# A change to a kernel

A Trainium2 kernel in raw Bass. Each change is traced through the code before it is run; then its result is given, and at the end why.

## The inputs

From the reference program:

~~~python
kernel_name = 'mk_xattn_ffn_d4_seqx_r4_e49ff5'
~~~

The reference program's inputs, by name, type and shape:

~~~text
x: float32 [8, 256, 256]
ctx_2048: float32 [8, 256, 512]
mask_BxS2_if0: int32 [8, 256]
mask_BxS2_fk1: float32 [8, 256]
L0_xattn_W_in: float32 [256, 256]
L0_xattn_b_in: float32 [256]
L0_xattn_g_res: float32 [256]
L0_xattn_g_init: float32 [512]
L0_ffn_g_info: float32 [12, 2, 256]
L0_ffn_W_qkv: float32 [256, 768]
L0_ffn_W_proj: float32 [256, 256]
L0_ffn_b_proj: float32 [256]
L1_xattn_w_qkv: float32 [768, 256]
L1_xattn_w_proj: float32 [256, 256]
L1_xattn_b_proj: float32 [256]
L1_ffn_router_w: float32 [8, 256]
L1_ffn_w1: float32 [256, 3072]
L1_ffn_w2: float32 [3072, 256]
L2_xattn_Wq: float32 [256, 1024]
L2_xattn_Wkv: float32 [512, 2048]
L2_xattn_null_kv: float32 [2, 64]
L2_xattn_Wout: float32 [1024, 256]
L2_xattn_ln_scale: float32 [256]
L2_xattn_ln_bias: float32 [256]
L2_ffn_k0: bool [512, 1024]
L2_ffn_k1: bool [1024, 1024]
L2_ffn_k2: bool [1024, 256]
L2_ffn_s0: float32 []
L2_ffn_s1: float32 []
L2_ffn_s2: float32 []
L3_xattn_W_src: float32 [512, 512]
L3_xattn_b_src: float32 [512]
L3_xattn_W_tgt: float32 [256, 256]
L3_xattn_b_tgt: float32 [256]
L3_xattn_W_out: float32 [256, 512]
L3_xattn_b_out: float32 [256]
L3_ffn_in_proj_w: float32 [768, 256]
L3_ffn_in_proj_b: float32 [768]
L3_ffn_out_proj_w: float32 [256, 256]
L3_ffn_out_proj_b: float32 [256]
L3_ffn_ln1_g: float32 [256]
L3_ffn_ln1_b: float32 [256]
L3_ffn_ln2_g: float32 [256]
L3_ffn_ln2_b: float32 [256]
L3_ffn_wg: float32 [256, 8]
L3_ffn_w1: float32 [8, 256, 1024]
L3_ffn_b1: float32 [8, 1024]
L3_ffn_w2: float32 [8, 1024, 256]
L3_ffn_b2: float32 [8, 256]
~~~

## The kernel

This version passes the check below. Parts that the changes do not touch are left out, as marked.

~~~python
from contextlib import ExitStack
import math
import numpy as np
import concourse.bass as bass
from concourse import mybir
STAGES = 8
F32 = mybir.dt.float32
BF16 = mybir.dt.bfloat16
F32R = mybir.dt.float32r
I32 = mybir.dt.int32
U32 = mybir.dt.uint32
U8 = mybir.dt.uint8
# ... lines 13 to 16 left out
B, N, D = 8, 256, 256
T = B * N
P = 128
KD = D // P
GT = 512
NG = T // GT
DC = 512
KC = DC // P
# ... lines 25 to 29 left out
def shape_constants():
# ... lines 31 to 54 left out
    at, cols = {}, 0
    for k, v in parts.items():
        at[k] = (cols, v.shape[1])
        cols += v.shape[1]
    return at, np.concatenate([v.astype(np.float32) for v in parts.values()], axis=1)
# ... lines 60 to 73 left out
        def sem(name):
            s = nc.alloc_semaphore(name=name)
            g.used.append(s)
            return s
# ... lines 78 to 82 left out
        g.sb, g.sem = sb, sem
        g.bank = [top.enter_context(nc.psum_tensor(f"bank{i}", [P, 512], F32)) for i in range(8)]
        g.X = sb("X", [P, KD, T])
        g.XN = sb("XN", [P, KD, T])
# ... lines 87 to 89 left out
        g.eps6 = sb("eps6", [P, 1])
        g.ln_cent = sb("ln_cent", [P, NG, KD, GT])
        g.ln_sq = sb("ln_sq", [P, 2, KD, GT])
        g.ln_mean = sb("ln_mean", [P, 4, P])
# ... lines 94 to 127 left out
def hold_pool(g, po):
    return po.tensor_tensor(g.pool_hold[:], g.eps5[:], g.eps6[:], ALU.add)
def start_phase(g):
    nc = g.nc
    loaded = g.sem("start_loaded")
    g.made = made = nc.alloc_semaphore(name="start_made")
    with nc.Block() as block:
        @block.sync
        def _(sp):
            sp.dma_start(g.cst[:], g.A["const"]).then_inc(loaded, 16)
            sp.wait_ge(loaded, 16)
        @block.vector
        def _(v):
            v.memset(g.eps5[:], EPS).then_inc(made, 1)
# ... lines 142 to 149 stand in the diff
    eps = (g.eps5 if eps is None else eps) if rms_gain is None else g.eps_rms
    mean, pick = g.c("mean"), g.c("pick")
    (mean_ready, mean_copied, mean_spread, centred, squared, var_ready, rooted, inverted, inv_spread, scaled, shifted,
# ... lines 153 to 158 stand in the diff
        if prefetch is not None or store is not None:
            @block.sync
            def _(sp):
                if prefetch is not None:
                    prefetch(sp)
                if store is not None:
                    stored = g.sem(f"{tag}_stored")
                    for gi in range(NG):
                        if gi == NG - 1:
                            sp.wait_ge(added_last, KD)
                        else:
                            sp.wait_ge(added, KD * (gi + 1))
                        sp.dma_start(part(feature_rows(store), gi), part(dst, gi)).then_inc(stored, 16)
                    sp.wait_ge(stored, 16 * NG)
        if prepare is not None or resid is not None:
            @block.gpsimd
            def _(po):
                if prepare is not None:
                    prepare(po)
                if resid is not None:
                    last = part(resid, NG - 1)
                    for k in range(KD):
                        po.tensor_scalar(last[:, k], last[:, k], shift[:, k:k + 1], None, ALU.add).then_inc(shift_added, 1)
                    for gi in range(NG - 1):
                        for k in range(KD):
                            po.wait_ge(shifted, KD * gi + k + 1)
                            po.tensor_tensor(part(dst, gi)[:, k], g.ln_cent[:, gi, k], part(resid, gi)[:, k], ALU.add)\
                              .then_inc(added, 1)
                    po.wait_ge(added, KD * (NG - 1))
        @block.tensor
        def _(pe):
            def chunk_sums(bank, c0, of):
                for k in range(KD):
                    for c in range(4):
                        mm = pe.matmul(bank[32 * c:32 * c + 32, c0:c0 + P], mean[:, 0:32], of[:, k, c * P:(c + 1) * P],
                                       start=(k == 0), stop=(k == KD - 1))
                return mm
            def spread(bank, of):
                for c in range(4):
                    mm = pe.matmul(bank[:, c * P:(c + 1) * P], pick[:, c * P:(c + 1) * P], of, start=True, stop=True)
                return mm
            def spread_mean(gi):
                pe.wait_ge(mean_copied, gi + 1)
                if gi >= 2:
                    pe.wait_ge(centred, gi - 1)
                spread(g.bank[gi % 2], g.ln_mean[:, gi]).then_inc(mean_spread, 1)
            def variances(gi):
                pe.wait_ge(squared, gi + 1)
                chunk_sums(g.bank[4 + gi], P, g.ln_sq[:, gi % 2]).then_inc(var_ready, 1)
            def spread_inverse(gi):
                pe.wait_ge(inverted, gi + 1)
                if gi >= 2:
                    pe.wait_ge(scaled, gi - 1)
# ... lines 212 to 221 stand in the diff
            for gi in range(NG):
                if gi + 2 < NG:
                    spread_mean(gi + 2)
                if early is not None:
                    early(pe, gi, scaled, rooted, centred, shifted)
                if gi + 1 < NG:
                    variances(gi + 1)
# ... lines 229 to 234 stand in the diff
                act.wait_ge(centred, gi + 1)
                if gi >= 2:
                    act.wait_ge(var_ready, gi - 1)
                act.activation(g.ln_sq[:, gi % 2], g.ln_cent[:, gi], ACT.Square).then_inc(squared, 1)
            def root(gi):
                act.wait_ge(var_ready, gi + 1)
                act.activation(g.ln_std[:, gi % 2], g.bank[4 + gi][:, P:2 * P], ACT.Sqrt, bias=eps[:]).then_inc(rooted, 1)
            def affine(gi):
                act.wait_ge(scaled, gi + 1)
                for k in range(KD):
                    o = part(dst, gi)[:, k] if resid is None else g.ln_cent[:, gi, k]
                    act.activation(o, g.ln_cent[:, gi, k], ACT.Identity, scale=gain[:, k:k + 1],
                                   bias=shift[:, k:k + 1]).then_inc(shifted, 1)
# ... lines 248 to 255 stand in the diff
                copy_mean(gi)
            for gi in range(NG):
                if gi == 0:
# ... lines 259 to 265 left out
                if aside is not None:
                    aside(act, gi)
                if table is not None and gi == NG - 1:
                    act.wait_ge(table_set, 1)
# ... lines 270 to 275 stand in the diff
                act.wait_ge(shifted, KD * (NG if resid is None else NG - 1))
        @block.vector
        def _(v):
            def centre(gi):
                v.wait_ge(mean_spread, gi + 1)
                v.tensor_tensor(g.ln_cent[:, gi], part(src, gi),
                                g.bank[gi % 2][:].unsqueeze(1).to_broadcast([P, KD, GT]), ALU.subtract).then_inc(centred, 1)
            def invert(gi):
                v.wait_ge(rooted, gi + 1)
# ... lines 285 to 287 left out
            def scale(gi):
                v.wait_ge(inv_spread, gi + 1)
                c, r = g.ln_cent[:, gi], g.bank[2 + gi % 2][:]
                if rms_gain is not None:
                    for k in range(KD):
                        w = v.scalar_tensor_tensor(part(dst, gi)[:, k], c[:, k], rms_gain[:, k:k + 1], r, ALU.mult, ALU.mult)
                elif by_position:
# ... lines 295 to 316 left out
            if resid is not None:
                v.wait_ge(shift_added, KD)
                for k in range(KD):
                    v.scalar_tensor_tensor(part(dst, NG - 1)[:, k], g.ln_cent[:, NG - 1, k], gain[:, k:k + 1],
                                           part(resid, NG - 1)[:, k], ALU.mult, ALU.add).then_inc(added_last, 1)
                v.wait_ge(added_last, KD)
def depool_layer(g):
    nc, A = g.nc, g.A
    ident, iota, chan = g.c("ident"), g.c("iota"), g.c("chan")
    with ExitStack() as ctx:
        sb = lambda n, s, dt=F32: g.sb("dp_" + n, s, dt, ctx)
        W = sb("W", [P, KD, D])
# ... lines 329 to 350 left out
        with nc.Block() as block:
            @block.sync
            def _(sp):
                sp.dma_start(lens[:], A["mask_BxS2_if0"]).then_inc(lens_in, 16)
                sp.dma_start(g.X[:], feature_rows(A["x"])).then_inc(x_in, 16)
# ... lines 356 to 415 left out
        late = sb("late", [P, 2, GT])
        age = sb("age", [P, 2, 2, GT])
        gd = sb("gd", [P, 2, 2, GT])
        plugged, lated, aged, decayed, rooted, inverted, scaled, out_ready, added = (g.sem("dq_" + n) for n in (
            "plug_spread", "late", "aged", "decayed", "rooted", "inverted", "patches_scaled", "out_ready", "added"))
        with nc.Block() as block:
            @block.tensor
            def _(pe):
# ... lines 424 to 429 left out
                def project_tokens(gi):
                    if gi >= 2:
                        pe.wait_ge(added, KD * (gi - 1))
                    for m in range(KD):
                        for k in range(KD):
                            pe.matmul(g.bank[2 * (gi % 2) + m][:], W[:, k, m * P:(m + 1) * P],
                                      g.XN[:, k, gi * GT:(gi + 1) * GT], start=(k == 0), stop=False,
                                      skip_group_check=True)
# ... lines 438 to 455 left out
            def _(act):
# ... lines 457 to 459 left out
                act.activation(rs[:], ss[:], ACT.Sqrt, scale=1.0 / DC, bias=g.eps5[:]).then_inc(rooted, 1)
# ... lines 461 to 468 left out
            def _(v):
# ... lines 470 to 488 left out
                def add(gi):
                    v.wait_ge(out_ready, gi + 1)
                    for m in range(KD):
                        x = g.X[:, m, gi * GT:(gi + 1) * GT]
                        v.scalar_tensor_tensor(x, g.bank[2 * (gi % 2) + m][:], bias[:, m:m + 1], x, ALU.add, ALU.add)\
                         .then_inc(added, 1)
                find_age(0)
                find_age(1)
                v.wait_ge(rooted, 1)
# ... lines 498 to 506 left out
                v.wait_ge(added, KD * NG)
class EarlyFront:
    def __init__(self, g, tag, banks, loads):
        self.banks = banks
        self.ready = g.sem(f"{tag}_shared_ready")
        self.ld = [g.sem(f"{tag}_loaded{j}") for j in range(2)] if loads else None
# ... lines 513 to 519 stand in the diff
    VR = 2 if GA == 4 else 1
    R = VR * len(groups)
    NR = B * R
    per = len(groups[0][0])
    W = per * keys
    KC = 1 if own_keys else keys // P
    NB = per * KC
    FILLS = NB
    HF = 256 // dh
# ... lines 529 to 534 left out
    PT = 3 if pairs else 2
    pT = sb("pT", [P, PT, GA * NB, 2, P])
    if not divide:
        sums = sb("sums", [P, 2, 2, HF])
        inv = sb("inv", [P, 2, 2, HF])
        wide = sb("wide", [P, 2, 2, HF, dh])
        spreadS = sb("spread", [P, 2, 512])
    outT = sb("outT", [P, OC, N])
    (scored, maxed, exped, turned, copied_v, copied_a, freed_v, freed_a, valued, inverted, widened, scaled) = (
        g.sem(f"{tag}_{n}") for n in ("scored", "maxed", "exped", "turned", "copied_by_vector", "copied_by_scalar",
                                      "freed_by_vector", "freed_by_scalar", "valued", "inverted",
                                      "widened", "scaled"))
    ready = g.sem(f"{tag}_shared_ready") if pre is None else pre.ready
    if n_loads:
        ld = [g.sem(f"{tag}_loaded{j}") for j in range(2)] if pre is None or pre.ld is None else pre.ld
    early = {} if pre is None else pre.banks
    S = [g.bank[u] for u in range(4)]
# ... lines 552 to 556 left out
    if divide:
        sums = sb("sums", [P, 2, 4 * per])
# ... lines 559 to 625 left out
    def wait_freed(eng, use):
        eng.wait_ge(freed_v if freer(use) == "v" else freed_a, freed_at[use])
# ... lines 628 to 638 left out
    with nc.Block() as block:
# ... lines 640 to 687 left out
        def _(pe):
# ... lines 689 to 720 left out
            def turn(n, f):
                fill = FILLS * n + f
                last = f if NB == 4 else 2 * f + 1
                pe.wait_ge(divided if divide else exped, 4 * n + last + 1)
# ... lines 725 to 735 left out
            def values(w):
# ... lines 737 to 745 left out
                for hh in range(per):
                    for c in range(2 if own_keys else KC):
                        for a in range(GA):
                            h = groups[r // VR][a][hh]
                            m, s, rows, begins, ends = slot_of(h)
                            if own_keys:
                                o = O[s:s + rows, m * N + c * P:m * N + (c + 1) * P]
                                p = pT[:, w % 2, a * NB + hh, c]
                                begin = end = True
                            else:
                                o = O[s:s + rows, m * N:(m + 1) * N]
                                p = pT[:, w % PT, a * NB + hh * KC + c].rearrange("p i q -> p (i q)")
                                begin, end = begins and c == 0, ends and c == KC - 1
# ... lines 759 to 816 left out
                            mm = pe.matmul(bank[:, m * REG:(m + 1) * REG], ro[:, m * P:(m + 1) * P],
                                           g.c("regsum")[0:RN, :], start=True, stop=True)
                mm.then_inc(ready, 1)
# ... lines 820 to 825 stand in the diff
                    shared(use)
                if 1 <= n <= NR:
                    turn(n - 1, 0)
                    turn(n - 1, 1)
                if FILLS == 4:
# ... lines 831 to 835 left out
                    if 1 <= n <= NR:
# ... lines 837 to 849 left out
        def _(act):
            act.activation(g.hold[:], g.eps5[:], ACT.Exp).then_inc(exp_table, 1)
            act.wait_ge(wl, 16 * n_weights)
            def exps(n, u):
# ... lines 854 to 864 left out
                e.then_inc(exped, 1)
            def copy_turned(n, f):
                act.wait_ge(turned, FILLS * n + f + 1)
                o = pT[:, n // 2 % 2, 4 * f:4 * f + 4, n % 2] if GA == 4 else pT[:, n % PT, :, f]
                act.activation(o, TB[f % 2][:].rearrange("p (j q) -> p j q", j=4), ACT.Copy).then_inc(copied_a, 1)
            def shared(use):
# ... lines 871 to 873 left out
                if use[0] == "reg":
                    act.wait_ge(reg_maxed, use[1] + 1)
                    e = act.activation(rp[:], bank[0:RN, 0:N], ACT.Exp, bias=rst[:, 0:1], accum_out=rst[:, 1:2])
                else:
# ... lines 878 to 880 left out
                    elif use[0] == "spread":
                        e = act.activation(spreadS[:, use[1] % 2], bank[:], ACT.Copy)
                    else:
                        e = act.activation(pnT[:], bank[0:heads, 0:N], ACT.Copy)
                e.then_inc(freed_a, 1)
            for use in first:
                shared(use)
            for n in range(NR + 3):
# ... lines 889 to 894 stand in the diff
                    if 1 <= n <= NR:
                        copy_turned(n - 1, 1)
                    if n < NR:
# ... lines 898 to 902 left out
                    if 1 <= n <= NR:
# ... lines 904 to 907 left out
                else:
                    if n < NR:
                        exps(n, 2)
                        exps(n, 3)
                    if 1 <= n <= NR:
# ... lines 913 to 918 left out
        def _(v):
            v.wait_ge(wl, 16 * n_weights)
            def maxima(n, u):
                v.wait_ge(scored, 4 * n + u + 1)
                v.tensor_reduce(nmax[:, n % 2, u], S[u][:, 0:W].rearrange("p (h k) -> p h k", h=per),
                                AX.X, ALU.max, negate=True).then_inc(maxed, 1)
# ... lines 925 to 928 left out
            def invert(f):
                v.wait_ge(exped, 4 * RF * (f + 1))
                v.reciprocal(inv[:, f % 2], sums[:, f % 2]).then_inc(inverted, 1)
# ... lines 932 to 935 left out
            def divide_round(n):
                v.wait_ge(exped, 4 * n + 4)
                v.reciprocal(inv[:, n % 2], sums[:, n % 2]).then_inc(inverted, 1)
# ... lines 939 to 944 left out
            def scale(f):
# ... lines 946 to 950 left out
                else:
                    wait_freed(v, ("spread", f))
# ... lines 953 to 957 left out
            def reg_queries(b):
                v.wait_ge(queries[1], b + 1)
# ... lines 960 to 965 left out
            def shared(use):
                bank = shared_bank(use)
                if use[0] == "reg" and use[2] == 0:
                    v.wait_ge(ready, ready_at[use])
                    v.tensor_reduce(rst[:, 0:1], bank[0:RN, 0:N], AX.X, ALU.max, negate=True).then_inc(reg_maxed, 1)
# ... lines 971 to 1028 left out
def register_attention_layer(g):
    nc, A = g.nc, g.A
    with ExitStack() as ctx:
# ... lines 1032 to 1045 left out
        front = qkv_front(g, Wqkv, qz, g.c("even16"), lambda b: kk[:, b % 2], lambda b: vz[:, b % 2],
                          lambda b: vv[:, b % 2])[1:]
# ... lines 1048 to 1052 left out
        with ExitStack() as inner:
# ... lines 1054 to 1061 left out
            def prefetch(sp):
# ... lines 1063 to 1067 left out
            def prepare(po):
# ... lines 1069 to 1111 left out
            with nc.Block() as block:
                @block.tensor
                def _(pe):
# ... lines 1115 to 1127 left out
                    def head_sums(bank, w, of):
                        for k in range(KD):
                            for j in range(2):
                                for gi in range(NG):
                                    c0 = gi * GT + j * N
                                    mm = pe.matmul(bank[32 * gi:32 * gi + 32, 0:N], w[:, k, j], of[:, k, c0:c0 + N],
                                                   start=(k == 0 and j == 0), stop=(k == KD - 1 and j == 1),
                                                   skip_group_check=True)
# ... lines 1136 to 1163 left out
                def _(act):
# ... lines 1165 to 1175 left out
                    pairs = vz[:, 0].rearrange("p t (a x) -> p (t a) x", x=64)
# ... lines 1177 to 1239 left out
        attention_stream(g, ctx, "ra", 16, 16, groups, N, front, (2, 3), q_of, k_of, lambda h, c, b: vz[:, b % 2, c, 32 * h:32 * h + 32], pair_slot,
                         project(Wp, KD), add_to_stream(g, bias), wp, 2, mask=mask, reg=reg, late=(1,),
                         made=lambda b, k: b == 0, queries=(make_queries, queries_made),
                         place=[[[("last_reg", 3)], [("reg", 0)], []],
# ... lines 1244 to 1246 left out
def project(W, chunks):
# ... lines 1248 to 1264 left out
def qkv_front(g, Wqkv, qz, even, keys_of, values_of, plain_values_of=None):
# ... lines 1266 to 1285 left out
    def take_values(v, bank, b):
        pairs = values_of(b).rearrange("p t (a x) -> p (t a) x", x=64)
# ... lines 1288 to 1296 left out
class HalfStack:
    def __init__(self, g, sb, keys):
        self.keys = keys
        self.q = sb("q", [P, KD, N])
        self.q_halves = sb("q_halves", [P, 2, 2, KD, 2, N], F32R)
        self.k_halves = sb("k_halves", [P, 2, KD, 2, 2 * N], F32R)
        self.k_rest = sb("k_rest", [P, KD, 2 * N], F32R)
        self.queries_split, self.keys_split = g.sem("ca_queries_split"), g.sem("ca_keys_split")
        self.queries_moved = [g.sem(f"ca_queries_moved{j}") for j in range(2)]
        self.keys_moved = [g.sem(f"ca_keys_moved{j}") for j in range(2)]
# ... lines 1307 to 1320 left out
    def move_queries(self, sp, b):
        sp.wait_ge(self.queries_split, 2 * b)
        for part in range(2):
            of = self.q_halves[:, part, b % 2]
            for s in range(0, P, 32):
                for odd in range(2):
                    at, to = s + 16 * odd, s + 16 * (1 - odd)
                    sp.dma_start(of[to:to + 16, :, odd].bitcast(F32), of[at:at + 16, :, odd].bitcast(F32))\
                      .then_inc(self.queries_moved[b % 2], 16)
    def move_keys(self, sp, b):
        sp.wait_ge(self.keys_split, 4 * b)
        for s in range(0, P, 32):
            for odd in range(2):
                at, to = s + 16 * odd, s + 16 * (1 - odd)
# ... lines 1335 to 1339 left out
def context_attention_layer(g):
    nc, A = g.nc, g.A
    with ExitStack() as ctx:
# ... lines 1343 to 1350 left out
        stack = HalfStack(g, sb, kk)
        def prefetch(sp):
# ... lines 1353 to 1355 left out
            for d in load(sp, 0):
                d.then_inc(pre.ld[0], 16)
        def prepare(po):
# ... lines 1359 to 1365 left out
        def load_after(sp, b, ready, ready_at, valued, R):
            sp.wait_ge(valued, R // 2 * (b + 1))
            if b >= 1:
                sp.wait_ge(stack.keys_split, 4 * b)
        front = qkv_front(g, Wqkv, None, None, lambda b: kk[:, b % 2, :, N:2 * N], lambda b: vv[:, b % 2, 2:4])
        def take_queries(v, bank, b):
# ... lines 1372 to 1376 left out
            if b >= 2:
                v.wait_ge(stack.queries_split, 2 * (b - 1))
            return v.tensor_scalar(stack.q[:].rearrange("p m n -> p (m n)"), bank[:], 0.25, None, ALU.mult)
        def take_keys(act, bank, b):
            if b >= 3:
                act.wait_ge(stack.keys_split, 4 * (b - 2))
            return act.activation(kk[:, b % 2, :, N:2 * N], bank[:].rearrange("p (m n) -> p m n", m=KD), ACT.Copy)
        front[0] = ("v", front[0][1], take_queries, False)
        front[1] = ("a", front[1][1], take_keys, False)
        pre = EarlyFront(g, "ca", {0: 4, 1: 5, 2: 0}, True)
        def early(pe, at, scaled, rooted, centred, shifted):
            if at == 2:
                pe.wait_ge(wl, 16 * 3)
                pe.wait_ge(scaled, 1)
                pe.wait_ge(rooted, 1)
                front[0][1](pe, g.bank[4], 0).then_inc(pre.ready, 1)
            elif at == 3:
                pe.wait_ge(rooted, 2)
                front[1][1](pe, g.bank[5], 0).then_inc(pre.ready, 1)
            elif at == 4:
                pe.wait_ge(centred, 3)
                front[2][1](pe, g.bank[0], 0).then_inc(pre.ready, 1)
        layer_norm_phase(g, "n1x", prefetch=prefetch, prepare=prepare, early=early)
        def q_of(h, i, b, part=None):
            s = 32 * ((h % 8) // 2)
            if b == 0:
                return qz[s:s + 32, h % 2, h // 8, i * P:(i + 1) * P]
            return stack.q_halves[s:s + 32, part, b % 2, h // 8, h % 2, i * P:(i + 1) * P]
        def k_of(h, i, b):
# ... lines 1406 to 1415 stand in the diff
    WIDTHS = [256] * 4 + [512] * 4
    first_col = [sum(WIDTHS[:e]) for e in range(E)]
    FC = WIDTH // P
# ... lines 1419 to 1422 left out
    with ExitStack() as ctx:
# ... lines 1424 to 1449 left out
        begun = sb("begun", [P, NT, E])
# ... lines 1451 to 1464 left out
        router, blank, made, zeroed, zs, padded = (g.sem("rf_" + n) for n in (
            "router_loaded", "router_blank", "made", "zero_made", "zeros_sent", "weights_padded"))
        wl = g.sem("rf_weights")
        na_loaded, na_made, na_taken = (g.sem("rf_na_" + n) for n in ("loaded", "keys_made", "keys_taken"))
        na_v_loaded, na_v_made, na_v_taken = (g.sem("rf_na_values_" + n) for n in ("loaded", "made", "taken"))
# ... lines 1470 to 1478 left out
        def prefetch(sp):
# ... lines 1480 to 1484 left out
        def prepare(po):
# ... lines 1486 to 1503 left out
        def early(pe, at, scaled, rooted, centred, shifted):
            if at == NG:
                pe.wait_ge(router, 16)
                for some in (range(NG - 1), (NG - 1,)):
                    pe.wait_ge(scaled, some[-1] + 1)
                    for k in range(KD):
                        for gi in some:
# ... lines 1511 to 1517 stand in the diff
                sp.dma_start(na_Wk, feature_rows(A["L2_xattn_Wkv"])[:, :, 0:KC * D]).then_inc(na_loaded, 16)
                for b in range(2):
                    sp.dma_start(na_cx[:, b], feature_rows(A["ctx"][:, b * N:(b + 1) * N])).then_inc(na_loaded, 16)
# ... lines 1521 to 1539 left out
                for gi in range(NG):
                    if gi >= 2:
                        sp.wait_ge(ret_turned, gi - 1)
                    for c in range(2):
                        at = c * T + gi * GT
# ... lines 1545 to 1708 left out
            def _(v):
                spread = lambda t: t[:].unsqueeze(2).to_broadcast([P, TT, E])
# ... lines 1711 to 1835 left out
def null_attention_layer(g, kk, v0):
# ... lines 1837 to 1840 left out
    with ExitStack() as outer:
        gain = g.sb("na_gain", [P, KD], F32, outer)
        shift = g.sb("na_shift", [P, KD], F32, outer)
        with ExitStack() as ctx:
# ... lines 1845 to 1856 left out
            def prefetch(sp):
# ... lines 1858 to 1863 left out
                sp.dma_start(gain[:], A["L2_xattn_ln_scale_col"]).then_inc(wl, 16)
                sp.dma_start(shift[:], A["L2_xattn_ln_bias_col"]).then_inc(wl, 16)
                for d in load(sp, 0):
                    d.then_inc(pre.ld[0], 16)
            def prepare(po):
# ... lines 1869 to 1906 left out
            pre = EarlyFront(g, "na", {0: 4, 2: 5}, True)
            def early(pe, at, scaled, rooted, centred, shifted):
                if at == 2:
                    pe.wait_ge(wq_loaded, 16)
                    pe.wait_ge(scaled, 1)
                    pe.wait_ge(rooted, 1)
                    front[0][1](pe, g.bank[4], 0).then_inc(pre.ready, 1)
                elif at == 3:
                    pe.wait_ge(rooted, 2)
                    front[2][1](pe, g.bank[5], 0).then_inc(pre.ready, 1)
            layer_norm_phase(g, "n2x", prefetch=prefetch, prepare=prepare, early=early)
            def load_after(sp, b, ready, ready_at, valued, R):
                if b == 0:
                    sp.wait_ge(pre.ld[0], 16)
                else:
# ... lines 1922 to 1927 stand in the diff
                             lambda h, i, b: kk[(h % 2) * DH:(h % 2 + 1) * DH, b % 2, h // 2, :],
                             lambda h, c, b: values_in(b)[:, c, h * DH:(h + 1) * DH],
                             lambda h: ((h % 4) // 2, (h % 2) * DH, DH, True, True),
                             project(Wo, IC), finish, wl, 5, load=load, n_loads=1, load_after=load_after,
                             null={"values": nv, "out": Wo}, divide=True, pairs=True, made=lambda b, k: (b < 2 and k in (1, 3, 5, 7)) or (b == 0 and k >= 8), pre=pre,
                             late=(8, 9, 10, 11),
                             place=[[[("front", 0)], [("front", 1)], []],
                                    [[("front", 2)], [("null",)], [("front", 3)]],
                                    [[("front", 4)], [("project",)], []],
                                    [[("front", 6)], [], []],
# ... lines 1938 to 1945 stand in the diff
    C1, C2 = F1 // P, F2 // P
    CT = C1 + C2
    with ExitStack() as ctx:
# ... lines 1949 to 1957 left out
        h = sb("h", [P, CT, 2, GT], F32R)
        xs = sb("xs", [P, 2, KD, GT], F32R)
        signs, scales, made = g.sem("sf_signs_loaded"), g.sem("sf_scales_loaded"), g.sem("sf_weights_made")
        def prefetch(sp):
# ... lines 1962 to 1967 left out
        def prepare(po):
            b0 = k0[:].bitcast(U8)
            po.wait_ge(signs, 48)
            lower = h[:, 0:KD].rearrange("p k s t -> p k (s t)")
            po.tensor_copy(W0[:], b0[:, 0:KD]).then_inc(made, 1)
# ... lines 1973 to 1979 stand in the diff
        def cols(gi):
            return slice(gi * GT, (gi + 1) * GT)
        with nc.Block() as block:
# ... lines 1983 to 1988 left out
            def _(pe):
# ... lines 1990 to 2012 left out
                def third(gi):
                    if gi == 0:
                        pe.wait_ge(tripled, C1 // 2 + 1)
                    else:
                        pe.wait_ge(added, KD * gi)
# ... lines 2018 to 2038 left out
            def _(act):
                act.wait_ge(scales, 48)
                act.activation(sc[:, 0:1], sc[:, 0:1], ACT.Copy, scale=4.0).then_inc(folded, 1)
                act.activation(sc[:, 1:2], sc[:, 1:2], ACT.Copy, scale=2.0).then_inc(folded, 1)
# ... lines 2043 to 2057 left out
            def _(v):
# ... lines 2059 to 2075 left out
                def add(gi):
                    v.wait_ge(y_ready, gi + 1)
                    for m in range(KD):
                        x = g.X[:, m, cols(gi)]
                        v.scalar_tensor_tensor(x, g.bank[6 + m][:], sc[:, 2:3], x, ALU.mult, ALU.add).then_inc(added, 1)
# ... lines 2081 to 2091 left out
def masked_attention_layer(g):
    nc, A = g.nc, g.A
    H, DH = 8, 32
    with ExitStack() as ctx:
# ... lines 2096 to 2113 left out
        def prefetch(sp):
# ... lines 2115 to 2118 left out
            for d in load(sp, 0):
                d.then_inc(pre.ld[0], 16)
# ... lines 2121 to 2126 left out
        def prepare(po):
# ... lines 2128 to 2168 left out
        front = [("v", q_product, q_take, False), ("v", k_product, k_take, True), ("v", v_product, v_take, True)]
        pre = EarlyFront(g, "ma", {0: 4, 1: 5, 2: 0}, True)
        def early(pe, at, scaled, rooted, centred, shifted):
            if at == 3:
                pe.wait_ge(projections, 32)
                pe.wait_ge(scaled, 1)
                pe.wait_ge(rooted, 1)
                q_product(pe, g.bank[4], 0).then_inc(pre.ready, 1)
            elif at == 4:
                pe.wait_ge(pre.ld[0], 16)
                pe.wait_ge(rooted, 2)
                k_product(pe, g.bank[5], 0).then_inc(pre.ready, 1)
                pe.wait_ge(centred, 3)
                v_product(pe, g.bank[0], 0).then_inc(pre.ready, 1)
        layer_norm_phase(g, "n3x", prefetch=prefetch, prepare=prepare, early=early)
# ... lines 2184 to 2188 left out
        def product(pe, bank, outT, b, extra):
            for m in range(KD):
                for k in range(2 * KD):
                    mm = pe.matmul(bank[:, m * N:(m + 1) * N], Wo[:, k, m * P:(m + 1) * P],
# ... lines 2193 to 2198 stand in the diff
                         lambda h, c, b: vv[:, b % 3, c, h * DH:(h + 1) * DH],
# ... lines 2200 to 2206 stand in the diff
    with ExitStack() as outer:
        Y = g.sb("pa_Y", [P, KD, T], F32, outer)
        gain = g.sb("pa_gain", [P, KD], F32, outer)
        shift = g.sb("pa_shift", [P, KD], F32, outer)
        with ExitStack() as ctx:
            sb = lambda n, s, dt=F32: g.sb("pa_" + n, s, dt, ctx)
            W = sb("W", [P, KD, 3 * D])
# ... lines 2214 to 2223 left out
            def prefetch(sp):
# ... lines 2225 to 2229 left out
                sp.dma_start(gain[:], A["L3_ffn_ln1_g_col"]).then_inc(wl, 16)
                sp.dma_start(shift[:], A["L3_ffn_ln1_b_col"]).then_inc(wl, 16)
            def prepare(po):
                for half in range(2):
                    r = 64 * half
                    po.tensor_copy(pq[r:r + NP], g.c("posq")[0:NP, :]).then_inc(made, 1)
# ... lines 2236 to 2242 stand in the diff
                        for k in range(KD):
                            mm = pe.matmul(bank[:, m * N:(m + 1) * N], W[:, k, (first + m) * P:(first + m + 1) * P],
                                           g.XN[:, k, b * N:(b + 1) * N], start=(k == 0), stop=(k == KD - 1))
# ... lines 2246 to 2257 left out
            def v_product(pe, bank, b):
                for t in range(2):
                    for k in range(KD):
                        mm = pe.matmul(bank[:, t * D:(t + 1) * D], g.XN[:, k, b * N + t * P:b * N + (t + 1) * P],
# ... lines 2262 to 2271 left out
            def finish(v, bank, b):
                for m in range(KD):
                    for i in range(2):
                        c0 = m * N + i * P
                        o = Y[:, m].rearrange("p (l n) -> p l n", l=B)[:, :, (2 * b + i) * NP:(2 * b + i + 1) * NP]
                        f = v.scalar_tensor_tensor(o, bank[:, c0:c0 + P].rearrange("p (l n) -> p l n", l=B),
                                                   bo[:, m:m + 1], g.XN[:, m, b * N + i * P:b * N + (i + 1) * P]
                                                   .rearrange("p (l n) -> p l n", l=B), ALU.add, ALU.add)
# ... lines 2280 to 2294 stand in the diff
    CAP = T // E
    FC = FF // P
    TT = T // P
# ... lines 2298 to 2300 left out
    with ExitStack() as outer:
        gain = g.sb("xl_gain", [P, KD], F32, outer)
        shift = g.sb("xl_shift", [P, KD], F32, outer)
        sent = nc.dram_tensor("xl_sent", (T, RW), F32).ap()
        back = nc.dram_tensor("xl_back", (2 * T + 1, D), F32).ap()
        with ExitStack() as ctx:
            sb = lambda n, s, dt=F32: g.sb("xl_" + n, s, dt, ctx)
            Wg = sb("Wg", [P, KD, 32])
            lgT = sb("lgT", [P, GT])
# ... lines 2310 to 2314 left out
            empty, spare, row, upper, place, half, number, tile1, halves16, gates = (sb(n, [P, TT]) for n in (
# ... lines 2316 to 2350 left out
            def load_weights(sp, e):
                for dst, src in ((w1[:, e % 2], A["L3_ffn_w1"][e * D:(e + 1) * D, :].rearrange("(k p) f -> p k f", p=P)),
# ... lines 2353 to 2355 left out
                    sp.dma_start(dst, src).then_inc(ldw[e % 2], 16)
            def prefetch(sp):
                sp.wait_ge(blank, 1)
                sp.dma_start(Wg[:, :, 0:E], feature_rows(A["L3_ffn_wg"])).then_inc(wl, 16)
                sp.dma_start(gain[:], A["L3_ffn_ln2_g_col"]).then_inc(wl, 16)
                sp.dma_start(shift[:], A["L3_ffn_ln2_b_col"]).then_inc(wl, 16)
# ... lines 2362 to 2366 left out
            def prepare(po):
# ... lines 2368 to 2380 left out
            def early(pe, at, scaled, rooted, centred, shifted):
                if at == NG:
                    pe.wait_ge(wl, 48)
                    pe.wait_ge(centred, NG)
# ... lines 2385 to 2392 left out
            with nc.Block() as block:
# ... lines 2394 to 2537 left out
                def _(v):
                    spread = lambda t: t[:].unsqueeze(2).to_broadcast([P, TT, E])
# ... lines 2540 to 2681 left out
~~~

## The check

Each version is built for the chip and then run in the instruction-level simulator with its race detector on. The run must end, and the outputs must be finite and agree with the reference within bounds. A version can fail by a data race, a semaphore race, a deadlock, NaN or inf, wrong values, a read of memory that it has not written, or a refusal by the build. The simulator fills memory that was never written with NaN and refuses most reads of bytes that still belong to an earlier tile.

## Change 1, to the kernel above

~~~diff
--- before.py
+++ after.py
@@ -142,8 +142,29 @@
             v.memset(g.eps6[:], 1e-6).then_inc(made, 1)
             v.memset(g.eps_rms[:], EPS * EPS / (1 + EPS)).then_inc(made, 1)
             v.memset(g.onesb[:], 1.0).then_inc(made, 1)
+class NormBegin:
+    def __init__(self, g, tag, src):
+        self.g, self.src = g, src
+        self.mean_ready, self.mean_copied, self.mean_spread = (
+            g.sem(f"{tag}_early_{n}") for n in ("mean_ready", "mean_copied", "mean_spread"))
+    def sums(self, pe, gi, bank):
+        for k in range(KD):
+            for c in range(4):
+                at = gi * GT + c * P
+                mm = pe.matmul(bank[32 * c:32 * c + 32, 0:P], self.g.c("mean")[:, 0:32], self.src[:, k, at:at + P],
+                               start=(k == 0), stop=(k == KD - 1), skip_group_check=True)
+        mm.then_inc(self.mean_ready, 1)
+    def copy(self, act, gi, bank):
+        act.wait_ge(self.mean_ready, gi + 1)
+        act.activation(self.g.ln_mean[:, gi], bank[:, 0:P], ACT.Copy).then_inc(self.mean_copied, 1)
+    def spread(self, pe, gi):
+        pe.wait_ge(self.mean_copied, gi + 1)
+        for c in range(4):
+            mm = pe.matmul(self.g.bank[gi][:, c * P:(c + 1) * P], self.g.c("pick")[:, c * P:(c + 1) * P],
+                           self.g.ln_mean[:, gi], start=True, stop=True)
+        mm.then_inc(self.mean_spread, 1)
 def layer_norm_phase(g, tag, src=None, dst=None, gain=None, shift=None, resid=None, rms_gain=None, eps=None,
-                     prefetch=None, prepare=None, by_position=False, loaded=None, aside=None, store=None, early=None, table=None):
+                     prefetch=None, prepare=None, by_position=False, loaded=None, aside=None, store=None, early=None, table=None, begun=None, begin=None):
     nc = g.nc
     src = g.X if src is None else src
     dst = g.XN if dst is None else dst
@@ -153,6 +174,8 @@
      added, folded, table_set, shift_added, added_last) = (g.sem(f"{tag}_{n}") for n in (
          "mean_ready", "mean_copied", "mean_spread", "centred", "squared", "var_ready", "rooted", "inverted",
          "inverse_spread", "scaled", "shifted", "added", "gain_folded", "root_table", "shift_added", "added_last"))
+    if begun is not None:
+        mean_ready, mean_copied, mean_spread = begun.mean_ready, begun.mean_copied, begun.mean_spread
     def part(t, gi):
         return t[:, :, gi * GT:(gi + 1) * GT]
     with nc.Block() as block:
@@ -212,10 +235,11 @@
                 spread(g.bank[2 + gi % 2], g.ln_rstd[:, gi % 2]).then_inc(inv_spread, 1)
             if loaded is not None:
                 pe.wait_ge(loaded, 16)
-            for gi in range(2):
-                chunk_sums(g.bank[4 + gi], 0, part(src, gi)).then_inc(mean_ready, 1)
-            spread_mean(0)
-            spread_mean(1)
+            if begun is None:
+                for gi in range(2):
+                    chunk_sums(g.bank[4 + gi], 0, part(src, gi)).then_inc(mean_ready, 1)
+                spread_mean(0)
+                spread_mean(1)
             for gi in range(2, NG):
                 chunk_sums(g.bank[4 + gi], 0, part(src, gi)).then_inc(mean_ready, 1)
             variances(0)
@@ -229,6 +253,14 @@
                 spread_inverse(gi)
             if early is not None:
                 early(pe, NG, scaled, rooted, centred, shifted)
+            if begin is not None:
+                pe.wait_ge(rooted, 2)
+                pe.wait_ge(centred, NG)
+                for gi in range(2):
+                    pe.wait_ge(added, KD * (gi + 1))
+                    begin.sums(pe, gi, g.bank[4 + gi])
+                for gi in range(2):
+                    begin.spread(pe, gi)
         @block.scalar
         def _(act):
             def square(gi):
@@ -248,8 +280,9 @@
             def copy_mean(gi):
                 act.wait_ge(mean_ready, gi + 1)
                 act.activation(g.ln_mean[:, gi], g.bank[4 + gi][:, 0:P], ACT.Copy).then_inc(mean_copied, 1)
-            copy_mean(0)
-            copy_mean(1)
+            if begun is None:
+                copy_mean(0)
+                copy_mean(1)
             act.activation(g.hold[:], eps[:], ACT.Sqrt).then_inc(table_set, 1)
             square(0)
             for gi in range(2, NG):
@@ -270,6 +303,9 @@
                     act.activation(g.hold[:], eps[:], table).then_inc(table_set, 1)
                 if gain is not None and gi >= 1:
                     affine(gi - 1)
+            if begin is not None:
+                for gi in range(2):
+                    begin.copy(act, gi, g.bank[4 + gi])
             if gain is not None:
                 if resid is None:
                     affine(NG - 1)
@@ -513,7 +549,8 @@
 def attention_stream(g, ctx, tag, heads, dh, groups, keys, front, front_at, q_of, k_of, v_of, slot_of, project, finish,
                      wl, n_weights, mask=None, own_keys=False, load=None, n_loads=0, load_after=None, null=None, reg=None,
                      stack=None,
-                     divide=False, pairs=False, made=lambda b, k: False, place=None, late=(), pre=None, queries=None):
+                     divide=False, pairs=False, made=lambda b, k: False, place=None, late=(), pre=None, queries=None,
+                     begin=None):
     nc = g.nc
     ident = g.c("ident")
     GA = len(groups[0])
@@ -820,6 +857,14 @@
             for use in first[len(early):]:
                 shared(use)
             for n in range(NR + 3):
+                if begin is not None and n == NR + 1:
+                    wait_freed(pe, ("project", 3))
+                    pe.wait_ge(exped, 4 * NR)
+                    begin.sums(pe, 0, S[2])
+                    begin.sums(pe, 1, S[3])
+                if begin is not None and n == NR + 2:
+                    begin.spread(pe, 0)
+                    begin.spread(pe, 1)
                 if n < NR:
                     scores(n)
                 for use in slots[n][0]:
@@ -889,6 +934,9 @@
                 if n < NR:
                     exps(n, 0)
                     exps(n, 1)
+                if begin is not None and n == NR + 1:
+                    begin.copy(act, 0, S[2])
+                    begin.copy(act, 1, S[3])
                 for use in slots[n][0]:
                     shared(use)
                 if FILLS == 4:
@@ -1406,10 +1454,12 @@
             s = 32 * ((h % 8) // 2)
             return kk[s:s + 32, 0, h // 8, :] if b == 0 else stack.k_halves[s:s + 32, b % 2, h // 8, h % 2, :]
         groups = [[[8 * m + 2 * a + odd] for a in range(4)] for m in range(2) for odd in range(2)]
+        g.begin = begin = NormBegin(g, "n1f", g.X)
         attention_stream(g, ctx, "ca", 16, 16, groups, 2 * N, front, (0, 4, 6), q_of, k_of,
                          lambda h, c, b: vv[:, b % 2, c, 32 * h:32 * h + 32], pair_slot,
                          project(Wp, KD), add_to_stream(g, bias), wl, 3, load=load, n_loads=2, load_after=load_after,
-                         stack=stack, pre=pre)
+                         stack=stack, pre=pre,
+                         begin=begin)
 def routed_ffn_layer(g, na_k, na_v):
     nc, A = g.nc, g.A
     E, WIDTH, NT, TT = 8, 512, 39, T // P
@@ -1511,7 +1561,7 @@
                             mm = pe.matmul(g.bank[0][32 * gi:32 * gi + 32, :], Wr[:, k], g.XN[:, k, gi * GT:(gi + 1) * GT],
                                            start=(k == 0), stop=(k == KD - 1), skip_group_check=True)
                 mm.then_inc(logits, 1)
-        layer_norm_phase(g, "n1f", prefetch=prefetch, prepare=prepare, early=early, table=ACT.Exp)
+        layer_norm_phase(g, "n1f", prefetch=prefetch, prepare=prepare, early=early, table=ACT.Exp, begun=g.begin)
         with nc.Block() as block:
             @block.sync
             def _(sp):
@@ -1922,6 +1972,7 @@
                     sp.wait_ge(ready, ready_at[("front", b, len(front) - 1)])
             def finish(v, bank, b):
                 return v.tensor_copy(g.XN[:, :, b * N:(b + 1) * N], bank[:].rearrange("p (m n) -> p m n", m=KD))
+            begin = NormBegin(g, "nax", g.XN)
             attention_stream(g, ctx, "na", H, DH, [[[2 * r], [2 * r + 1]] for r in range(H // 2)], N + 1, front,
                              [k * 8 // 12 for k in range(12)],
                              lambda h, i, b: qq[(h % 2) * DH:(h % 2 + 1) * DH, b % 2, h // 2, i * P:(i + 1) * P],
@@ -1938,8 +1989,11 @@
                                     [[("front", 8)], [("front", 5)], []],
                                     [[("front", 9)], [], []],
                                     [[("front", 10)], [("front", 7)], []],
-                                    [[("front", 11)], [], []]])
-        layer_norm_phase(g, "nax", src=g.XN, dst=g.X, gain=gain, shift=shift, resid=g.X, eps=g.eps6)
+                                    [[("front", 11)], [], []]],
+                             begin=begin)
+        g.begin = NormBegin(g, "n2f", g.X)
+        layer_norm_phase(g, "nax", src=g.XN, dst=g.X, gain=gain, shift=shift, resid=g.X, eps=g.eps6, begun=begin,
+                         begin=g.begin)
 def sign_ffn_layer(g):
     nc, A = g.nc, g.A
     F1, F2 = 1024, 1024
@@ -1973,7 +2027,7 @@
             po.tensor_copy(lower, b0[:, KD:2 * KD]).then_inc(made, 1)
             po.wait_ge(made, 2)
             po.tensor_tensor(W0[:], W0[:], lower, ALU.subtract).then_inc(made, 1)
-        layer_norm_phase(g, "n2f", prefetch=prefetch, prepare=prepare)
+        layer_norm_phase(g, "n2f", prefetch=prefetch, prepare=prepare, begun=g.begin)
         x_hi, x_split, h_ready, relu, h_hi, h_split, y_ready, added, folded, decoded, tripled = (g.sem("sf_" + n) for n in (
             "x_rounded", "x_split", "hidden_ready", "relu", "hidden_rounded", "hidden_split", "output_ready", "added",
             "scale_doubled", "decoded_by_scalar", "decoded_by_pool"))
@@ -2193,6 +2247,7 @@
                                    g.XN[:, k, b * N:(b + 1) * N] if k < KD else outT[:, k - KD],
                                    start=(k == 0), stop=(k == 2 * KD - 1))
             return mm
+        g.begin = begin = NormBegin(g, "n3f", g.X)
         attention_stream(g, ctx, "ma", H, DH, [[[h, h + 4] for h in range(4)]], N, front, (0, 0, 1),
                          lambda h, i, b: qq[(h % 4) * DH:(h % 4 + 1) * DH, b % 2, h // 4, i * P:(i + 1) * P],
                          lambda h, i, b: kk[(h % 4) * DH:(h % 4 + 1) * DH, b % 2, h // 4, :],
@@ -2200,7 +2255,8 @@
                          lambda h: (h // 4, (h % 4) * DH, DH, True, True),
                          product, add_to_stream(g, bo), wl, 5, mask=mask, pre=pre, load=load, n_loads=1, load_after=load_after,
                          late=(2,), place=[[[("front", 1)], [("project",)], [("front", 0)]],
-                                           [[("front", 2)], [("spread",)], []]])
+                                           [[("front", 2)], [("spread",)], []]],
+                         begin=begin)
 def position_attention_layer(g, out):
     nc, A = g.nc, g.A
     H, DH, NP = 4, 64, 16
@@ -2236,7 +2292,7 @@
                     for c in range(2):
                         po.tensor_copy(pk[r:r + NP, c], g.c("posk")[0:NP, :]).then_inc(made, 1)
                 po.wait_ge(made, 6)
-            layer_norm_phase(g, "n3f", prefetch=prefetch, prepare=prepare, by_position=True)
+            layer_norm_phase(g, "n3f", prefetch=prefetch, prepare=prepare, by_position=True, begun=g.begin)
             def two_chunks(first):
                 def product(pe, bank, b):
                     for m in range(KD):
@@ -2280,15 +2336,17 @@
                 return f
             def rows(h):
                 return slice((h % 2) * DH, (h % 2 + 1) * DH)
+            begin = NormBegin(g, "npa", Y)
             attention_stream(g, ctx, "pa", H, DH, [[[0, 2], [1, 3]]], P, front, (0, 0, 0),
                              lambda h, i, b: qq[rows(h), b % 2, h // 2, i * P:(i + 1) * P],
                              lambda h, i, b: kk[rows(h), b % 2, h // 2, i * P:(i + 1) * P],
                              lambda h, c, b: vv[:, b % 4, c, h * DH:(h + 1) * DH],
                              lambda h: (h // 2, (h % 2) * DH, DH, True, True),
                              project(Wo, KD), finish, wl, 7, mask=mask, own_keys=True, divide=True, late=(2,),
-                             place=[[[("front", 2)], [("front", 1)], [("front", 0), ("project",)]]])
+                             place=[[[("front", 2)], [("front", 1)], [("front", 0), ("project",)]]],
+                             begin=begin)
         expert_layer(g, out, lambda prefetch, prepare, early: layer_norm_phase(g, "npa", src=Y, dst=g.XN, gain=gain, shift=shift,
-                                                                   prefetch=prefetch, prepare=prepare, early=early, table=ACT.Exp))
+                                                                   prefetch=prefetch, prepare=prepare, early=early, table=ACT.Exp, begun=begin))
 def expert_layer(g, out, norm):
     nc, A = g.nc, g.A
     E, FF = 8, 1024
~~~

### Trace

1. The hunks in order.
- `NormBegin`: three semaphores per tag. `sums` writes columns 0:128 of a given bank, `copy` writes `ln_mean[:, 0..1]`, and `spread` writes banks 0 and 1.
- `layer_norm_phase`: new `begun` and `begin`. With `begun`, the three mean semaphores are aliased and the first two sums, copies and spreads are skipped.
- Its tensor tail with `begin`: waits on `rooted`, `centred`, `added`, then sums into banks 4 and 5 and spreads into banks 0 and 1. Its scalar tail: two copies.
- `attention_stream`: at n = NR+1, sums into S[2] and S[3]; at n = NR+2, spreads; on scalar, copies at NR+1.
- Callers: ca to n1f, na to nax, nax to n2f, ma to n3f, pa to npa. Source is X, XN, X, X, Y respectively.

2. Semaphore counts with `begun`. `sums` brings `mean_ready` to 1 and 2, the copies bring `mean_copied` to 2, and the spreads bring `mean_spread` to 2. The phase then issues sums for gi = 2, 3 (NG = 2048/512 = 4), reaching 4. `copy_mean(2)` waits for 3, and `spread_mean(2)` waits `mean_copied >= 3` and `centred >= 1`. `centre(0)` waits 1, already met. Each alias has a single incrementing engine (PE, scalar, PE), so the totals match the old ones.

3. Could the attention sums overwrite scores still being read? S[2] and S[3] are banks 2 and 3. `pe.wait_ge(exped, 4 * NR)` follows every exponential, including the last on those banks, and `scores(n)` runs only for n < NR. `maxima` on the same bank precedes the exponential through its bias. The spreads into banks 0 and 1 come a round later, under the same wait. `NB` and the left-out shared uses might use other banks; `S = [g.bank[u] for u in range(4)]` is the printed set for scores. That closes on the printed lines.

4. PSUM accumulation in `sums`. For each k the four c values go to partitions 32c..32c+31, so four groups occupy four separate quadrants of one bank. The Trainium skill's PSUM page makes the zero region the bank by the written quadrants, so the `start=True` of c = 1 leaves c = 0 alone. With KD = 2, k = 1 accumulates. Matmul output is float32 into PSUM, and the copy is read by scalar, which may read PSUM. Legal.

5. The nax to n2f handover. `added` is incremented by gpsimd for gi = 0, 1, 2; PE waits 2 and 4. Those need `shifted` up to 4, produced by `affine(0)` and `affine(1)`, which the scalar loop issues at gi = 1 and 2, before `begin.copy`. No cycle appears. Bank 4's and 5's variance columns are released by `rooted >= 2`, and banks 0 and 1 by `centred >= NG`. The old `ln_mean[:, 0]` was read by a PE spread issued before the new sums, and the TensorE page states that matmuls complete in program order; the copy waits on the new sums. This closes.

6. Do the sums of ca, na and ma read finished data? They wait `wait_freed(pe, ("project", 3))`. Group gi = 0 reads tokens 0..511, batches 0 and 1; gi = 1 reads 512..1023, batches 2 and 3. For na, `finish` writes `g.XN[:, :, b * N:(b + 1) * N]`, which is contiguous by batch, so batch 3's release covers all of 0..1023. `add_to_stream`'s body is left out, but its name and the X layout fit the same mapping. For na, R = number of head pairs, and n = NR+1 is late enough that project 3 has been issued. No fault for XN.

7. Does the same wait cover Y in pa? Its `finish` writes `Y[:, m].rearrange("p (l n) -> p l n", l=B)[:, :, (2 * b + i) * NP:(2 * b + i + 1) * NP]`. With T = 2048, B = 8, NP = 16: l has stride 256 and n runs over 256. Batch b writes columns 256·l + 32b .. 256·l + 32b + 31 for every l.
- Batch 0: 0..31, 256..287, and so on to 1792..1823.
- Batch 3: 96..127, 352..383, and so on.
- Batch 7: 224..255, 480..511, and so on.
So after batch 3, each 256-column block holds only its first 128 columns.

8. `begin.sums(pe, 0, S[2])` reads `self.src[:, k, at:at + P]` with at = 0, 128, 256, 384. c = 0 reads 0..127, written by batches 0 to 3. c = 1 reads 128..255, which batches 4 to 7 write. c = 3 reads 384..511, likewise. For gi = 1 the same holds at 640 and 896.

9. Could batches 4 to 7 nevertheless be complete by n = NR+1? Here GA = 2, so VR = 1, one group, R = 1 and NR = 8; the hook runs at the top of n = 9. `turn(7, ...)` is issued at n = 8, and the loop extends to n = 10 to drain values and projection. The exact slot table is left out. If project 7 is drained at n = 10, its products are issued by PE after the new sums, and PE issues in order, so columns 224..255 cannot have been written. Even with projection at an earlier slot, nothing printed makes PE wait for `finish` beyond project 3; `exped >= 32` is a scalar count and does not cover the vector write of batch 7 to Y.

10. What lies in those bytes? `Y = g.sb("pa_Y", [P, KD, T], F32, outer)` is new in this layer, and the printed lines show only `finish` as its writer. No memset of Y is printed. The sums therefore meet bytes that Y has never written, either fresh NaN or an earlier layer's tensor. Batch 5 may additionally be written by vector while PE reads, an unordered pair.

11. Remaining place: npa now takes `mean_spread` of groups 0 and 1 from those sums, so their means would be wrong even if the read were allowed. The other handovers found no fault. The certain event is the early read of Y's unwritten columns; whether a race with an intermediate batch is reported before it depends on timing. A premature read refused as stale or unwritten is forecast first, with a race report as the nearest alternative.

Verdict before the run: it reads memory that it has not written, or goes out of bounds (chance of passing: 5 in 100).

### Result

The version read memory that it had not written, or went out of bounds.

~~~text
RuntimeError: Attempt to read data for sbuf tensor pa_Y (id: 204) accessed memory that's potentially conflicting with
  - ma_Ws (line 72, 
~~~

## Trying a fix

Steps 7 to 10 found it: the message's pa_Y is their Y, read over bytes of the earlier ma_Ws (message cut after line 72). No 512-token group completes before batch 7, so pa alone must give up its early sums; the other sources fill batch by batch.

~~~diff
--- before.py
+++ after.py
@@ -2337,5 +2337,4 @@
             def rows(h):
                 return slice((h % 2) * DH, (h % 2 + 1) * DH)
-            begin = NormBegin(g, "npa", Y)
             attention_stream(g, ctx, "pa", H, DH, [[[0, 2], [1, 3]]], P, front, (0, 0, 0),
                              lambda h, i, b: qq[rows(h), b % 2, h // 2, i * P:(i + 1) * P],
@@ -2344,8 +2343,7 @@
                              lambda h: (h // 2, (h % 2) * DH, DH, True, True),
                              project(Wo, KD), finish, wl, 7, mask=mask, own_keys=True, divide=True, late=(2,),
-                             place=[[[("front", 2)], [("front", 1)], [("front", 0), ("project",)]]],
-                             begin=begin)
+                             place=[[[("front", 2)], [("front", 1)], [("front", 0), ("project",)]]])
         expert_layer(g, out, lambda prefetch, prepare, early: layer_norm_phase(g, "npa", src=Y, dst=g.XN, gain=gain, shift=shift,
-                                                                   prefetch=prefetch, prepare=prepare, early=early, table=ACT.Exp, begun=begin))
+                                                                   prefetch=prefetch, prepare=prepare, early=early, table=ACT.Exp))
 def expert_layer(g, out, norm):
     nc, A = g.nc, g.A
~~~

With `begun` left at None, npa issues its own sums, copies and spreads after the attention block, when all of Y is written, as in the passing kernel. Three semaphores fewer are taken. The handovers into n1f, nax, n2f and n3f stay, and they come before the failing read, so they likely ran. The remaining risk is a race in one of them that is reported only later, for instance through a left-out bank use. Chance of passing: 88 in 100.

The patched version passed the check.

The run confirms the cure: without the early sums npa forms all its means after the attention block, when Y is complete; on a chip it was not run. It gives up one of five handovers, the overlap of npa's first means with pa. "The other sources fill batch by batch" is printed for XN in na; for X in ca and ma it rests on the left-out `add_to_stream`. It is not true of X in nax, which is filled by 512-token groups; there the waits on `added` cover the early sums. The printed lines show no other place to mend.

## Why change 1 failed

A count of finished batches covers a token range only where those batches' writes fill it; the rule here is the code's own column arithmetic, met by the simulator's refusal of bytes that still belong to an earlier tile. Before the change the end of the attention block stood between `finish` and the means of Y. A chip could be harmed: wherever `finish` had not yet written, its matmul would add stale numbers into the means (not run).

The trace in hindsight. The forecast was right, and for the right cause. Steps 7 and 8 decided it, and recounted they hold. Step 9 leaned on the left-out slot table for when project 7 runs, and step 6 on the left-out `add_to_stream`. Step 3 was wrong to say that it closes on the printed lines: `shared_bank` and most of `exps` are left out, and `EarlyFront` puts a front product of ca and ma on bank 0. The pass settles that the handovers out of ca, na, nax and ma hold in the simulator. The message settles step 10's choice: the bytes were an earlier layer's. The possible race with batch 5 and the wrong npa means are gone from the patched version, which removes the early read of Y.

To carry over. When a read is moved ahead to start on a count of its producer's finished steps, map the columns that each counted step writes onto the columns that the early read takes.
